# A change to a kernel

A Trainium2 kernel in raw Bass for eight cores. Each change is traced through the code before it is run; then its result is given, and at the end why.

## The inputs

From the reference program:

~~~python
kernel_name = 'mk_seq_postln_d1_jaxref_1024_4c9ab9'
def setup_inputs(seed: int = 0):
    np.random.seed(seed)
    _w = jnp.asarray
    def _L0_attn_setup():
        import jax, jax.numpy as jnp
        import numpy as np
        import math
        B, T, C = (2, 2048, 1024)
        H, L = (16, 64)
        DH = C // H
        DHE = DH // 2
        THETA = 10000.0
        def _rope_cache(t, dim):
            inv_freq = 1.0 / THETA ** (jnp.arange(0, dim, 2, dtype=jnp.float32) / dim)
            freqs = jnp.arange(t, dtype=jnp.float32)[:, None] * inv_freq[None, :]
            emb = jnp.concatenate((freqs, freqs), axis=-1)
            return (jnp.cos(emb), jnp.sin(emb))
        def _apply_rope(x, cos, sin):
            x1 = x[..., 0::2]
            x2 = x[..., 1::2]
            rot = jnp.stack((-x2, x1), axis=-1).reshape(x.shape)
            return x * cos[None, None] + rot * sin[None, None]
        key = jax.random.key(seed)
        ks = jax.random.split(key, 10)
        s = 0.02
        return {'x': jax.random.normal(ks[0], (B, T, C), jnp.float32), 'Wq_down': jax.random.normal(ks[1], (C, H * L), jnp.float32) * s, 'Wk_down': jax.random.normal(ks[2], (C, H * L), jnp.float32) * s, 'Wv_down': jax.random.normal(ks[3], (C, H * L), jnp.float32) * s, 'Wq_up_c': jax.random.normal(ks[4], (L, DHE), jnp.float32) * s, 'Wq_up_e': jax.random.normal(ks[5], (L, DHE), jnp.float32) * s, 'Wk_up_c': jax.random.normal(ks[6], (L, DHE), jnp.float32) * s, 'Wk_up_e': jax.random.normal(ks[7], (L, DHE), jnp.float32) * s, 'Wv_up': jax.random.normal(ks[8], (L, DH), jnp.float32) * s, 'Wc': jax.random.normal(ks[9], (C, C), jnp.float32) * s}
    _L0_attn_in = _L0_attn_setup()
    def _L0_ffn_setup():
        import jax, jax.numpy as jnp
        import numpy as np
        EMB_DIM = 1024
        HIDDEN = int(2 / 3 * 4 * EMB_DIM)
        NUM_EXPERTS = 8
        TOP_K = 2
        B, S = (4, 1024)
        key = jax.random.key(seed)
        ks = jax.random.split(key, 5)
        sc = 1.0 / np.sqrt(EMB_DIM)
        sh = 1.0 / np.sqrt(HIDDEN)
        return {'x': jax.random.normal(ks[0], (B, S, EMB_DIM), dtype=jnp.float32), 'Wg': jax.random.normal(ks[1], (NUM_EXPERTS, EMB_DIM), dtype=jnp.float32) * sc, 'W1': jax.random.normal(ks[2], (NUM_EXPERTS, HIDDEN, EMB_DIM), dtype=jnp.float32) * sc, 'W2': jax.random.normal(ks[3], (NUM_EXPERTS, HIDDEN, EMB_DIM), dtype=jnp.float32) * sc, 'W3': jax.random.normal(ks[4], (NUM_EXPERTS, EMB_DIM, HIDDEN), dtype=jnp.float32) * sh}
    _L0_ffn_in = _L0_ffn_setup()
    _d = {
        "L0_attn_x": _L0_attn_in["x"],
        "L0_attn_Wq_down": _L0_attn_in["Wq_down"],
        "L0_attn_Wk_down": _L0_attn_in["Wk_down"],
        "L0_attn_Wv_down": _L0_attn_in["Wv_down"],
        "L0_attn_Wq_up_c": _L0_attn_in["Wq_up_c"],
        "L0_attn_Wq_up_e": _L0_attn_in["Wq_up_e"],
        "L0_attn_Wk_up_c": _L0_attn_in["Wk_up_c"],
        "L0_attn_Wk_up_e": _L0_attn_in["Wk_up_e"],
        "L0_attn_Wv_up": _L0_attn_in["Wv_up"],
        "L0_attn_Wc": _L0_attn_in["Wc"],
        "L0_ffn_Wg": _L0_ffn_in["Wg"],
        "L0_ffn_W1": _L0_ffn_in["W1"],
        "L0_ffn_W2": _L0_ffn_in["W2"],
        "L0_ffn_W3": _L0_ffn_in["W3"],
    }
    _x0 = _d["L0_attn_x"]
    _d["L0_attn_x"] = jax.random.normal(jax.random.fold_in(jax.random.key(seed), 1), (8, 2048, 1024), dtype=_x0.dtype)
    del _x0
    return _d
~~~

## The kernel

This version passes the check below. Parts that the changes do not touch are left out, as marked.

~~~python
import numpy as np
import concourse.bass as bass
import concourse.mybir as mybir
from concourse.bass_utils import run_bass_kernel_spmd
from contextlib import ExitStack
F32 = mybir.dt.float32
I32 = mybir.dt.int32
BF16 = mybir.dt.bfloat16
AX = mybir.AxisListType.X
ALU = mybir.AluOpType
AF = mybir.ActivationFunctionType
T = 2048
C = 1024
NCT = 8
NH = 16
NPAIR = 8
NTB = 16
NE = 8
NHT = 22
HIDP = 2816
EPS = 1e-5
SCALE = 0.125
CAP = 576
HALF = CAP // 2
CTILES = (128, 128, 128, 128, 64)
NCTL = len(CTILES)
ROWS = 2048
BIG = 4096
RING = 16
OVB = 4
ROOT = float(0x5f3759df)
NU = 32
NW = 64
FOLDS = [(0, 0), (1, 0), (2, 0), (2, 1), (2, 2), (2, 3), (0, 1), (1, 1),
# ... lines 35 to 38 left out
PAIR_SWAP = [i ^ 1 for i in range(32)]
def steps_of(u):
    return 4 * (u // 8 + 1)
# ... lines 42 to 44 left out
NSTEP = STEP0[-1]
def where(g):
    u = 0
    while STEP0[u + 1] <= g:
        u += 1
    return u, g - STEP0[u]
def low(u, kc):
    return max(0, kc - 4 * (u // 8)) * 128
def first_jobs():
    out = [("F", f, h) for f in (0, 1) for h in range(2)] + [("Q", 0, 0), ("K", 0, 0)]
    out += [("F", f, h) for f in range(2, 6) for h in range(2)]
    out += [("V", 0, i) for i in range(4)]
    out += [("F", f, h) for f in (6, 7) for h in range(2)] + [("Q", 1, 0), ("K", 1, 0)]
    return out
def second_jobs():
    return [("F", f, h) for f in range(8, NF0) for h in range(2)]
def output_jobs(w):
    out = []
    if 0 <= w < NW // 2:
        out.append(("W", w, 0))
    if w >= 4 and w % 2 == 0 and (w - 4) // 2 < NTB:
        out.append(("G", (w - 4) // 2, 0))
    if w in (12, 20):
        out.append(("P", (w - 12) // 8, 0))
    if 0 <= w - 2 < NW // 2:
        out.append(("X", w - 2, 0))
    return out
def unit_jobs(u):
    tc, p = u // 8, u % 8
    out = []
    if tc == 0 and p + 2 < NPAIR:
        out += [("F", f, h) for f in (NF0 + 2 * p, NF0 + 2 * p + 1) for h in range(2)]
    if u + 2 < NU:
        out += [("Q", u + 2, 0), ("K", u + 2, 0)]
    if p < 4:
        out.append(("V", 2 * tc + 1, p))
    elif tc < 3:
        out.append(("V", 2 * tc + 2, p - 4))
    return out + output_jobs(u - 8)
BATCHES = [(0, 4), (4, 4), (8, 4), (12, 3), (15, 1)]
NQ = len(BATCHES)
LAST_OF = {t0 + n - 1: q for q, (t0, n) in enumerate(BATCHES)}
LAST_JOBS = [("G", 10, 0), ("W", 24, 0), ("W", 25, 0), ("W", 26, 0), ("X", 22, 0),
             ("X", 23, 0), ("W", 27, 0), ("G", 11, 0), ("W", 28, 0), ("W", 29, 0),
             ("X", 24, 0), ("X", 25, 0), ("W", 30, 0), ("G", 12, 0), ("W", 31, 0),
             ("X", 26, 0), ("X", 27, 0), ("G", 13, 0), ("P", 2, 0), ("X", 28, 0),
             ("X", 29, 0), ("G", 14, 0), ("X", 30, 0), ("X", 31, 0), ("P", 3, 0),
             ("G", 15, 0), ("P", 4, 0), ("N", 0, 0)]
JOBS = {}
BANK = {}
BEFORE = {}
EMPTIED = {}
ORDER = first_jobs() + second_jobs()
for _u in range(NU):
    ORDER += unit_jobs(_u)
_n = {"D": 0, "A": 0}
_in = {}
for _i, _k in enumerate(ORDER + LAST_JOBS):
    _e = "A" if _k[0] in "FVX" else "D"
    _n[_e] += 1
    JOBS[_k] = _i
    EMPTIED[_k] = (_e, _n[_e])
    BANK[_k] = 6 + _i % 2 if _i < len(ORDER) else (_i - len(ORDER)) % 8
    BEFORE[_k] = _in[BANK[_k]] if BANK[_k] in _in else None
    _in[BANK[_k]] = _k
def halves(key):
    return 2 if key[0] in "QKVW" else 1
def chunk_table(u):
    parts = [(k, h) for k in unit_jobs(u) for h in range(halves(k))]
    n = steps_of(u)
    m = len(parts)
    return [parts[s * m // n:(s + 1) * m // n] for s in range(n)]
def _host_consts():
    theta = 10000.0
    inv = 1.0 / theta ** (np.arange(0, 32, 2, dtype=np.float64) / 32.0)
    tt = np.arange(T, dtype=np.float64)[:, None] * inv[None, :]
    emb = np.concatenate([tt, tt], axis=1)
    sign = np.where(np.arange(32) % 2 == 0, -1.0, 1.0)[:, None]
    cs = np.zeros((2, 128, T), dtype=np.float32)
    for base in (0, 64):
        cs[0, base:base + 32, :] = 1.0
        cs[0, base + 32:base + 64, :] = np.cos(emb).T
        cs[1, base + 32:base + 64, :] = np.sin(emb).T * sign
    return np.ascontiguousarray(cs.reshape(2, 128, 4, 512).transpose(2, 1, 0, 3))
def _route_consts():
    rc = np.zeros((128, 16 + 32 + 128), dtype=np.float32)
    rc[:, 0:16] = np.arange(16)[None, :] * 128 + np.arange(128)[:, None]
    rc[:, 16:48] = np.tile(8.0 - np.arange(8), 4)[None, :]
    rc[:, 48:176] = np.triu(np.ones((128, 128)), 1)
    return rc
def build():
    nc = bass.Bass("TRN2", target_bir_lowering=False)
    x_d = nc.dram_tensor("x", [T, C], F32, kind="ExternalInput").ap()
    xT_d = nc.dram_tensor("xT", [C, T], F32, kind="ExternalInput").ap()
    wt_d = [nc.dram_tensor(n, [C, C], F32, kind="ExternalInput").ap()
            for n in ("wqT", "wkT", "wvT")]
    wc_d = nc.dram_tensor("wc", [C, C], F32, kind="ExternalInput").ap()
    bd_d = nc.dram_tensor("bd", [128, 3, 128], F32, kind="ExternalInput").ap()
    wgT_d = nc.dram_tensor("wgT", [C, NE], F32, kind="ExternalInput").ap()
    w12_d = nc.dram_tensor("w12", [NE, NHT, 128, NCT * 256], F32,
                           kind="ExternalInput").ap()
    w12l_d = nc.dram_tensor("w12l", [NE, 128, NCT * 128], F32, kind="ExternalInput").ap()
    w3_d = nc.dram_tensor("w3", [NE, NHT, 128, C], F32, kind="ExternalInput").ap()
    cs_d = nc.dram_tensor("cs", [4, 128, 2, 512], F32, kind="ExternalInput").ap()
    rc_d = nc.dram_tensor("rc", [128, 176], F32, kind="ExternalInput").ap()
    out_d = nc.dram_tensor("out", [T, C], F32, kind="ExternalOutput").ap()
    acc_d = nc.dram_tensor("acc", [T, C], F32, kind="Internal").ap()
    keep_d = nc.dram_tensor("keep", [T, C], F32, kind="Internal").ap()
    xb_d = nc.dram_tensor("xb", [T, C], BF16, kind="Internal").ap()
    meta_d = nc.dram_tensor("meta", [NE * ROWS, 4], I32, kind="Internal").ap()
    es = ExitStack()
    def sem(name):
        return es.enter_context(nc.semaphore(name))
    def at(name, shape, dt, offset):
        return nc.alloc_sbuf_tensor_at(name, shape, dt, offset=offset)
    pS = es.enter_context(nc.psum_tensor("pS", [128, 2048], F32))
    px = [es.enter_context(nc.psum_tensor(f"px{i}", [128, 512], F32))
          for i in range(4)]
    def bank(b, rows=slice(0, 128), lo=0, hi=512):
        if b < 4:
            return pS[rows, b * 512 + lo:b * 512 + hi]
        return px[b - 4][rows, lo:hi]
    def spare(key):
        return BANK[key]
    place = [16512]
    def small(name, shape, dt, width):
        o = place[0]
        place[0] = o + -(-width // 32) * 32
        return at(name, shape, dt, o)
    ident_bf = small("ident_bf", [128, 128], BF16, 256)
    ones_bf = small("ones_bf", [128, 128], BF16, 256)
    cshift = small("cshift", [128, 2], F32, 8)
    nmean = small("nmean", [128, 2], F32, 8)
    rc = small("rc_s", [128, 48], F32, 192)
    stats = small("stats", [128, 2, 2, 6], F32, 96)
    mv = small("mv", [128, 2, 2], F32, 16)
    rstd = small("rstd", [128, 2], F32, 8)
    nmr = small("nmr", [128, 2], F32, 8)
    var = small("var", [128, 2], F32, 8)
    hvar = small("hvar", [128, 2], F32, 8)
    seed = small("seed", [128, 2], I32, 8)
    nt = small("nt", [128, 2], F32, 8)
    ohb = small("ohb", [128, 4, 8], BF16, 64)
    runf = small("runf", [128, 8], F32, 32)
# ... lines 189 to 213 left out
    KT = at("KT", [128, NPAIR, T], BF16, oK)
    V = at("V", [128, NTB, C], BF16, oK + 32768)
# ... lines 216 to 218 left out
    x1b = at("x1b", [128, 2, C], BF16, oR + 40960)
    P = at("P", [128, 4, 2, 512], BF16, oR + 45056)
    QT = at("QT", [128, 3, 512], BF16, oR + 53248)
# ... lines 222 to 226 left out
    def early(name, shape, dt, width):
        o = gap[0]
        gap[0] = o + -(-width // 32) * 32
        return at(name, shape, dt, o)
# ... lines 231 to 276 left out
    s_fill = sem("s_fill")
    s_xr = [sem(f"s_xr{i}") for i in range(2)]
    s_res = sem("s_res")
    s_ln = sem("s_ln")
    s_rs = sem("s_rs")
    s_x1 = sem("s_x1")
    s_xs = [sem(f"s_xs{i}") for i in range(2)]
    s_ch = sem("s_ch")
    s_ge = sem("s_ge")
    s_pl = sem("s_pl")
    s_ms = sem("s_ms")
    s_fl = sem("s_fl")
    s_z = sem("s_z")
# ... lines 290 to 306 left out
    def bc8(ap, n):
        return ap.rearrange("p (j o) -> p j o", o=1).to_broadcast([128, n, 8])
    def rows_of(tb):
        return xlast[:, tb - 14, :] if tb >= 14 else xres[:, tb % 2, :]
    def scores_psum(g):
        o = 1024 * (g % 2)
        return pS[:, o:o + 1024].rearrange("p (h n) -> p h n", h=2)
    def third_psum(k, h):
        rows = CTILES[k % NCTL]
        if rows == 64:
            return bank(4 + 2 * (k % 2), slice(64 * h, 64 * h + 64))
        return bank(4 + 2 * (k % 2) + h)
    def done(key):
        return JOBS[key] + 1
    def emptied_by_dve(key):
        assert EMPTIED[key][0] == "D"
        return EMPTIED[key][1]
    def emptied_by_act(key):
        assert EMPTIED[key][0] == "A"
        return EMPTIED[key][1]
    masked = []
    for g in range(NSTEP):
        u, kc = where(g)
        masked.append((masked[-1] if masked else 0) + (kc >= 4 * (u // 8)))
    IOA = bass.IndirectOffsetOnAxis
    last_token = nc.gpsimd.to_reg(T - 1)
    last_row = nc.gpsimd.to_reg(NE * ROWS - 1)
    with nc.Block() as block:
        @block.gpsimd
        def _(g):
            g.dma_start(out=bd[:], in_=bd_d).then_inc(s_bd, 16)
            def x_load(tc):
                if tc >= 2:
                    g.wait_ge(s_job, max(done(("K", 8 * (tc - 2) + 7, 0)),
                                         done(("V", 2 * (tc - 2) + 1, 3))))
                g.dma_start(out=xT[:, tc % 2, :, :],
                            in_=xT_d[:, tc * 512:(tc + 1) * 512].rearrange(
                                "(c p) t -> p c t", p=128)).then_inc(s_xT[tc % 2], 16)
            def raw_load(f):
                m, p = FOLDS[f]
                if f >= 8:
                    g.wait_ge(s_job, done(("F", f - 8, 1)))
                g.dma_start(out=raw[:, f % 8, :], in_=wt_d[m][p * 128:(p + 1) * 128, :]
                            ).then_inc(s_raw[f % 8], 16)
# ... lines 351 to 353 left out
            g.memset(cshift[:, 0:1], -20.0)
            g.memset(cshift[:, 1:2], EPS).then_inc(s_const, 1)
            for f in range(2, 8):
                raw_load(f)
# ... lines 358 to 379 left out
            def w12_load(j):
                if j >= RING:
                    g.wait_ge(s_h2, j - RING + 1)
                e, ht = j // NHT, j % NHT
                tile = w12s[:, j % RING].rearrange("p ct m h -> p (ct m h)")
                if ht == NHT - 1:
                    g.dma_start(out=tile[:, 0:NCT * 128], in_=w12l_d[e]
                                ).then_inc(s_w12[j % RING], 16)
                else:
                    g.dma_start(out=tile, in_=w12_d[e, ht]).then_inc(s_w12[j % RING], 16)
            def w3_load(e, ht):
                if e > 0 and ht == 0:
                    g.wait_ge(s_w3, NCTL * e)
                g.dma_start(out=w3s[:, ht, :], in_=w3_d[e, ht]
                            ).then_inc(s_w3l[ht // 11], 16)
            def scatter_meta(q):
                t0, n = BATCHES[q]
                if q == 0:
                    g.wait_ge(s_fill, 16)
                g.wait_ge(s_pl, 7 * (q + 1))
                for tb in range(t0, t0 + n):
                    for c in range(2):
                        g.indirect_dma_start(
                            out=meta_d, out_offset=IOA(ap=slot[:, tb, c:c + 1], axis=0),
                            in_=mrow[:, tb, c, :], in_offset=None,
                            bounds_check=last_row, oob_is_err=False
                        ).then_inc(s_ms, 16)
            for u in range(NU):
# ... lines 408 to 411 left out
                if u == 3:
                    g.dma_start(out=wcb[:], in_=wc_d.rearrange("(ct p) f -> p ct f", p=128)
                                ).then_inc(s_wc, 16)
                if p == 7 and tc < 2:
                    x_load(tc + 2)
                if u == 22:
                    scatter_meta(0)
                if u == 30:
                    scatter_meta(1)
                if tc == 3 and p < 7:
                    if p == 0:
                        g.wait_ge(s_job, done(("K", 24, 0)))
                        w12_load(0)
                    g.wait_ge(s_job, done(("K", 25 + p, 0)))
                    w12_load(p + 1)
                    if p == 5:
                        g.wait_ge(s_job, done(("V", 7, 3)))
                        for j in range(8, 12):
                            w12_load(j)
                if u == NU - 1:
                    g.wait_ge(s_job, done(("K", NU - 1, 0)))
                    for j in range(12, RING):
                        w12_load(j)
                for kc in range(4 * tc, steps_of(u)):
                    st = STEP0[u] + kc
                    lo = low(u, kc)
                    blk = P[:, st % 4, :, lo:lo + 128]
# ... lines 439 to 448 left out
            def x_gather(e):
                g.wait_ge(s_mt[e], 16 * 2)
                if e == 0:
                    g.wait_ge(s_z, NCTL)
                else:
                    g.wait_ge(s_tp, 2 * NCTL * e)
                for i, rows in enumerate(CTILES):
                    g.indirect_dma_start(
                        out=xrow[i][0:rows, :], out_offset=None, in_=xb_d,
                        in_offset=IOA(ap=mt[0:rows, e, i, 0:1], axis=0),
                        bounds_check=last_token, oob_is_err=False).then_inc(s_xg[i], 16)
            def acc_gather(e):
                if e > 0:
                    for i in range(3):
                        g.wait_ge(s_as[i], 16 * len(range(i, NCTL * e, 3)))
                for i, rows in enumerate(CTILES):
                    g.indirect_dma_start(
                        out=accg[0:rows, i, :], out_offset=None, in_=acc_d,
                        in_offset=IOA(ap=mt[0:rows, e, i, 0:1], axis=0),
                        bounds_check=last_token, oob_is_err=False).then_inc(s_ag, 16)
            for i in range(2):
                g.wait_ge(s_xs[i], 16 * 3 * NTB // 2)
            x_gather(0)
            g.wait_ge(s_job, done(("X", NW // 2 - 1, 0)))
            g.memset(accg[:], 0.0).then_inc(s_z, 1)
            for ht in range(NHT):
                w3_load(0, ht)
            g.wait_ge(s_z, NCTL + 2)
            acc_gather(0)
            def acc_scatter(e, i):
                k, rows = e * NCTL + i, CTILES[i]
                g.wait_ge(s_r, k + 1)
                g.indirect_dma_start(
                    out=acc_d, out_offset=IOA(ap=mt[0:rows, e, i, 1:2], axis=0),
                    in_=rb[0:rows, k % 3, :], in_offset=None,
                    bounds_check=last_token, oob_is_err=False).then_inc(s_as[k % 3], 16)
            def out_scatter(e, i):
                k, rows = e * NCTL + i, CTILES[i]
                g.wait_ge(s_y, k + 1)
                g.indirect_dma_start(
                    out=out_d, out_offset=IOA(ap=mt[0:rows, e, i, 2:3], axis=0),
                    in_=yb[0:rows, k % 2, :], in_offset=None,
                    bounds_check=last_token, oob_is_err=False).then_inc(s_os[k % 2], 16)
# ... lines 492 to 512 left out
        def _(s):
            def cs_load(tc):
                if tc >= 2:
                    s.wait_ge(s_rp, 4 * 8 * (tc - 1))
                s.dma_start(out=cs[:, tc % 2, :, :], in_=cs_d[tc]
                            ).then_inc(s_cs[tc % 2], 16)
# ... lines 519 to 521 left out
            cs_load(2)
            def x_rows(tb):
                s.dma_start(out=rows_of(tb), in_=x_d[tb * 128:(tb + 1) * 128, :]
                            ).then_inc(s_xr[tb % 2], 16)
            s.wait_ge(s_job, done(("F", len(FOLDS) - 1, 1)))
            x_rows(0)
            x_rows(1)
            for tb in range(NTB):
                rows = slice(tb * 128, (tb + 1) * 128)
                s.wait_ge(s_x1, 2 * tb + 1)
                s.dma_start(out=xb_d[rows, :], in_=x1b[:, tb % 2, :]
                            ).then_inc(s_xs[tb % 2], 16)
                s.wait_ge(s_x1, 2 * tb + 2)
                for dst in (acc_d, keep_d):
                    s.dma_start(out=dst[rows, :], in_=rows_of(tb)
                                ).then_inc(s_xs[tb % 2], 16)
                if tb == 1:
                    cs_load(3)
                if tb + 2 < 14:
                    s.wait_ge(s_xs[tb % 2], 16 * 3 * (tb // 2 + 1))
                    x_rows(tb + 2)
                if tb == 10:
                    s.wait_ge(s_rp, 4 * NU)
                if tb == 10 or tb == 11:
                    s.wait_ge(s_xr[tb % 2], 16 * 7)
                    x_rows(tb + 4)
            s.wait_ge(s_ms, 16 * 2 * NTB)
            for e in range(NE):
                s.dma_start(out=mt[:, e, 0:4, :],
                            in_=meta_d[e * ROWS:e * ROWS + 512, :].rearrange(
                                "(i p) c -> p i c", p=128)).then_inc(s_mt[e], 16)
                s.dma_start(out=mt[0:64, e, 4, :],
                            in_=meta_d[e * ROWS + 512:e * ROWS + CAP, :]
                            ).then_inc(s_mt[e], 16)
        @block.tensor
        def _(t):
            def spare_free(key):
                if BEFORE[key] is not None:
                    who, count = EMPTIED[BEFORE[key]]
                    t.wait_ge(s_jD if who == "D" else s_jA, count)
            def fold(key):
                _, f, h = key
                m, p = FOLDS[f]
                if h == 0:
                    t.wait_ge(s_raw[f % 8], 16 * (f // 8 + 1))
                spare_free(key)
                for ci in range(4):
                    ct = 4 * h + ci
                    mm = t.matmul(bank(spare(key), lo=ci * 128, hi=ci * 128 + 128),
                                  lhsT=raw[:, f % 8, ct * 128:(ct + 1) * 128],
                                  rhs=bd[:, m, :], start=True, stop=True)
                mm.then_inc(s_job, 1)
            def project(key, half):
# ... lines 575 to 577 left out
                if half == 0:
                    spare_free(key)
                    t.wait_ge(s_jA, emptied_by_act(("F", FOLDS.index((m, p)), 1)))
                    t.wait_ge(s_xT[tc % 2], 16 * (tc // 2 + 1))
                for ct in range(4 * half, 4 * half + 4):
# ... lines 583 to 615 left out
                if half == 1:
                    mm.then_inc(s_job, 1)
            def transposed(key):
                _, x, _ = key
                tb, h = x // 2, x % 2
                spare_free(key)
                t.wait_ge(s_x1, 2 * tb + 1)
                for ci in range(4):
                    ct = 4 * h + ci
                    mm = t.matmul(bank(spare(key), lo=ci * 128, hi=ci * 128 + 128),
                                  lhsT=x1b[:, tb % 2, ct * 128:(ct + 1) * 128],
                                  rhs=ident_bf[:], start=True, stop=True)
                mm.then_inc(s_job, 1)
            def gates(key):
                tb = key[1]
                spare_free(key)
                t.wait_ge(s_jA, emptied_by_act(("X", 2 * tb + 1, 0)))
                for ct in range(NCT):
                    mm = t.matmul(bank(spare(key), hi=8), lhsT=x1T[:, ct, :],
                                  rhs=wgb[:, ct, :], start=(ct == 0),
                                  stop=(ct == NCT - 1))
                mm.then_inc(s_job, 1)
# ... lines 638 to 651 left out
            def count(key):
                spare_free(key)
                t.wait_ge(s_pl, 7 * NQ)
                t.matmul(bank(spare(key), hi=8), lhsT=ones_bf[:], rhs=runb[:], start=True,
                         stop=True).then_inc(s_job, 1)
# ... lines 657 to 734 left out
            t.wait_ge(s_E, NSTEP)
            t.wait_ge(s_yc, NU)
            t.wait_ge(s_lz, NU)
            for key in LAST_JOBS:
                for half in range(halves(key)):
# ... lines 740 to 759 left out
            def last_tile(e):
                j = e * NHT + NHT - 1
                t.wait_ge(s_w12[j % RING], 16 * (j // RING + 1))
                t.wait_ge(s_s1, j)
                tile = w12s[:, j % RING].rearrange("p ct m h -> p (ct m h)")
                for ct in range(NCT):
                    for h in range(2):
                        mm = t.matmul(bank(h, hi=HALF),
                                      lhsT=tile[:, ct * 128:(ct + 1) * 128],
                                      rhs=xg[:, e % 2, ct, h * HALF:(h + 1) * HALF],
                                      start=(ct == 0), stop=(ct == NCT - 1))
                mm.then_inc(s_h2, 1)
# ... lines 772 to 819 left out
        def _(v):
            def scale_and_bias(done, o, p, b):
                c = slice(b, b + 1)
                v.wait_ge(done, o)
                v.tensor_scalar_add(var[p, c], mv[p, b, 1:2], EPS).then_inc(done, 1)
                v.wait_ge(done, o + 1)
                v.tensor_scalar(seed[p, c], var[p, c].bitcast(I32), 1, None,
                                op0=ALU.logical_shift_right).then_inc(done, 1)
                v.tensor_scalar_mul(hvar[p, c], var[p, c], -0.5).then_inc(done, 1)
                v.wait_ge(done, o + 3)
                v.tensor_scalar(rstd[p, c].bitcast(I32), seed[p, c], -1.0, ROOT,
# ... lines 831 to 844 left out
            def rotate(key):
                kind, u, _ = key
                tc, p = u // 8, u % 8
                r = 2 * u + "QK".index(kind)
                b = bank(spare(key))
                v.wait_ge(s_job, done(key))
                v.wait_ge(s_cs[tc % 2], 16 * (tc // 2 + 1))
                if r > 0:
                    v.wait_ge(s_rp, 2 * r)
                v.tensor_mul(rt1[:], b, cs[:, tc % 2, 0, :])
                v.stream_shuffle(rt2[:], b, PAIR_SWAP).then_inc(s_jD, 1)
                v.wait_ge(s_jD, emptied_by_dve(key))
                v.tensor_mul(rt2[:], rt2[:], cs[:, tc % 2, 1, :]).then_inc(s_rp, 1)
                v.wait_ge(s_rp, 2 * r + 1)
                if kind == "K":
                    dst = KT[:, p, tc * 512:(tc + 1) * 512]
                else:
                    dst = QT[:, u % 3, :]
                    if u >= 3:
                        v.wait_ge(s_S, STEP0[u - 2])
                v.tensor_add(dst, rt1[:], rt2[:]).then_inc(s_rp, 1)
            def take_y(u):
                v.wait_ge(s_AV, STEP0[u + 1])
                if u == 0:
                    v.wait_ge(s_fill, 16)
                else:
                    v.wait_ge(s_nrm, u)
                v.tensor_copy(ysb[:], bank(4)).then_inc(s_yc, 1)
            def scale_y(u):
                tc, p = u // 8, u % 8
                v.wait_ge(s_yc, u + 1)
                v.wait_ge(s_rz, u + 1)
                if p == 0 and tc == 1:
                    v.wait_ge(s_job, done(("F", len(FOLDS) - 1, 1)))
                if p == 0 and tc >= 2:
                    v.wait_ge(s_job, done(("W", 8 * (tc - 2) + 7, 0)))
                v.tensor_mul(yT[:, tc % 2, p, :], ysb[:], rsum[:]).then_inc(s_nrm, 1)
            def residual(key):
                _, w, _ = key
                tb, fh = w // 2, w % 2
                b = tb % 2
                x = rows_of(tb)
                c = slice(fh * 512, fh * 512 + 512)
                v.wait_ge(s_job, done(key))
                if fh == 0:
                    v.wait_ge(s_xr[b], 16 * (tb // 2 + 1))
                v.tensor_add(x[:, c], bank(spare(key)), x[:, c]).then_inc(s_jD, 1)
                if fh == 1:
                    o = 3 * tb
                    v.wait_ge(s_jD, emptied_by_dve(key))
                    if tb >= 2:
                        v.wait_ge(s_x1, 2 * tb - 2)
                    v.bn_stats(stats[:, b, 0, :], x[:, 0:512])
                    v.bn_stats(stats[:, b, 1, :], x[:, 512:1024]).then_inc(s_ln, 1)
                    v.wait_ge(s_ln, o + 1)
                    v.bn_aggr(mv[:, b, :], stats[:, b, :, :]).then_inc(s_ln, 1)
                    v.wait_ge(s_ln, o + 2)
                    v.tensor_scalar_mul(nmean[:, b:b + 1], mv[:, b, 0:1], -1.0
                                        ).then_inc(s_ln, 1)
            def choose(q):
                t0, n = BATCHES[q]
                o = 15 * q
                rr = rc[:, 16:16 + 8 * n].rearrange("p (j e) -> p j e", e=8)
                v.wait_ge(s_jD, emptied_by_dve(("G", t0 + n - 1, 0)))
                v.reduce_max(m1[:, 0:n], lg[:, 0:n, :], axis=AX).then_inc(s_ch, 1)
                v.wait_ge(s_ch, o + 1)
                v.tensor_tensor(eq[:, 0:n, :], lg[:, 0:n, :], bc8(m1[:, 0:n], n), op=ALU.is_ge).then_inc(s_ch, 1)
                v.wait_ge(s_ch, o + 2)
                v.tensor_mul(wt[:, 0:n, :], eq[:, 0:n, :], rr).then_inc(s_ch, 1)
                v.wait_ge(s_ch, o + 3)
                v.reduce_max(k1[:, 0:n], wt[:, 0:n, :], axis=AX).then_inc(s_ch, 1)
                v.wait_ge(s_ch, o + 4)
                v.tensor_tensor(oh1[:, 0:n, :], wt[:, 0:n, :], bc8(k1[:, 0:n], n), op=ALU.is_equal
                                ).then_inc(s_ch, 1)
                v.wait_ge(s_ch, o + 5)
                v.scalar_tensor_tensor(lg2[:, 0:n, :], in0=oh1[:, 0:n, :], scalar=-1e30, in1=lg[:, 0:n, :],
                                       op0=ALU.mult, op1=ALU.add).then_inc(s_ch, 1)
                v.wait_ge(s_ch, o + 6)
                v.reduce_max(m2[:, 0:n], lg2[:, 0:n, :], axis=AX).then_inc(s_ch, 1)
                v.wait_ge(s_ch, o + 7)
                v.tensor_tensor(eq[:, 0:n, :], lg2[:, 0:n, :], bc8(m2[:, 0:n], n), op=ALU.is_ge).then_inc(s_ch, 1)
                v.wait_ge(s_ch, o + 8)
                v.tensor_mul(wt[:, 0:n, :], eq[:, 0:n, :], rr).then_inc(s_ch, 1)
                v.wait_ge(s_ch, o + 9)
                v.reduce_max(k2[:, 0:n], wt[:, 0:n, :], axis=AX).then_inc(s_ch, 1)
                v.wait_ge(s_ch, o + 10)
                v.tensor_tensor(oh2[:, 0:n, :], wt[:, 0:n, :], bc8(k2[:, 0:n], n), op=ALU.is_equal
                                ).then_inc(s_ch, 1)
                v.wait_ge(s_ch, o + 11)
                v.tensor_sub(gd[:, 0:n], m2[:, 0:n], m1[:, 0:n]).then_inc(s_ch, 1)
                v.tensor_add(ohb[:, 0:n, :], oh1[:, 0:n, :], oh2[:, 0:n, :]).then_inc(s_ch, 1)
                v.tensor_tensor(lo1[:, 0:n], k1[:, 0:n], k2[:, 0:n], op=ALU.is_gt).then_inc(s_ch, 1)
                v.wait_ge(s_ch, o + 14)
                v.scalar_tensor_tensor(ra[:, 0:n], in0=lo1[:, 0:n], scalar=float(BIG),
                                       in1=rc[:, t0:t0 + n], op0=ALU.mult,
                                       op1=ALU.add).then_inc(s_ch, 1)
# ... lines 941 to 978 left out
            def logits(key):
                tb = key[1]
                q = [i for i, (t0, n) in enumerate(BATCHES) if t0 <= tb < t0 + n][0]
                v.wait_ge(s_job, done(key))
                if tb == BATCHES[q][0] and q > 0:
                    v.wait_ge(s_ch, 15 * q)
                v.tensor_copy(lg[:, tb - BATCHES[q][0], :], bank(spare(key), hi=8)
                              ).then_inc(s_jD, 1)
# ... lines 987 to 990 left out
            for key in first_jobs():
                if key[0] in "QK":
                    rotate(key)
            for u in range(NU):
                if u > 0:
                    take_y(u - 1)
                if u in (19, 27):
                    choose((u - 19) // 8)
                for key in unit_jobs(u):
                    if key[0] in "QK":
                        rotate(key)
                    if key[0] == "Q":
                        if u > 0:
                            scale_y(u - 1)
                    elif key[0] == "W":
                        if u + 2 >= NU:
                            scale_y(u - 1)
                        residual(key)
                    elif key[0] == "G":
                        logits(key)
                    elif key[0] == "P":
                        place_tokens(key[1])
            take_y(NU - 1)
            scale_y(NU - 1)
            for key in LAST_JOBS:
                if key[0] == "W":
                    residual(key)
                elif key[0] == "G":
                    logits(key)
                    if key[1] in LAST_OF:
                        choose(LAST_OF[key[1]])
                elif key[0] == "P":
                    place_tokens(key[1])
# ... lines 1024 to 1031 left out
            def gated(e, ht):
                j = e * NHT + ht
                v.wait_ge(s_s1, j + 1)
                v.wait_ge(s_h2, j + 1)
                if ht == 0 and e > 0:
                    v.wait_ge(s_w3, NCTL * e)
                p, o = (slice(0, 128), 1024) if ht < NHT - 1 else (slice(64, 128), 0)
                v.tensor_mul(hidden[p, ht, :].rearrange("p (b n) -> p b n", b=2),
                             s1b[p, j % 2, :].rearrange("p (b n) -> p b n", b=2),
                             pS[p, o:o + 1024].rearrange("p (b n) -> p b n", b=2)
                             [:, :, 0:HALF]).then_inc(s_hg, 1)
# ... lines 1043 to 1057 left out
            def moments(e, i):
                k, p = e * NCTL + i, slice(0, CTILES[i])
                b = k % 2
                v.wait_ge(s_r, k + 1)
                if k >= 2:
                    v.wait_ge(s_y, k - 1)
                v.bn_stats(stats[p, b, 0, :], rb[p, k % 3, 0:512])
                v.bn_stats(stats[p, b, 1, :], rb[p, k % 3, 512:1024]).then_inc(s_fs, 1)
                v.wait_ge(s_fs, 13 * k + 1)
                v.bn_aggr(mv[p, b, :], stats[p, b, :, :]).then_inc(s_fs, 1)
                scale_and_bias(s_fs, 13 * k + 2, p, b)
            for e in range(NE):
# ... lines 1070 to 1079 left out
        def _(a):
            def emptied(key):
                kind, i, h = key
                b = bank(spare(key))
                quarters = b.rearrange("p (c q) -> p c q", c=4)
                a.wait_ge(s_job, done(key))
                if kind == "F":
                    m, p = FOLDS[i]
                    if m < 2:
                        dst = wf[:, p, m, 4 * h:4 * h + 4, :]
                    else:
                        dst = wv[:, 4 * h:4 * h + 4, p * 128:(p + 1) * 128]
                    a.activation(dst, quarters, AF.Identity, scale=(SCALE, 1.0, 1.0)[m]
                                 ).then_inc(s_jA, 1)
                elif kind == "V":
                    tc, hh = i // 2, i % 2
                    a.activation(V[:, 4 * tc + h, hh * 512:(hh + 1) * 512], b, AF.Identity
                                 ).then_inc(s_jA, 1)
                else:
                    hx = i % 2
                    a.activation(x1T[:, 4 * hx:4 * hx + 4, :], quarters, AF.Identity
                                 ).then_inc(s_jA, 1)
            def log_sums(u):
                a.wait_ge(s_AV, STEP0[u + 1])
                if u > 0:
                    a.wait_ge(s_nrm, u)
                a.activation(rsum[:], bank(5), AF.Ln).then_inc(s_lz, 1)
            def invert_sums(u):
                a.wait_ge(s_lz, u + 1)
                a.activation(rsum[:], rsum[:], AF.Exp, scale=-1.0).then_inc(s_rz, 1)
            def normalized(tb):
                b = tb % 2
                c = slice(b, b + 1)
                x = rows_of(tb)
                a.wait_ge(s_ln, 3 * tb + 3)
                if tb >= 2:
                    a.wait_ge(s_xs[b], 16 * 3 * (tb // 2))
                    a.wait_ge(s_job, done(("X", 2 * (tb - 2) + 1, 0)))
                a.activation(var[:, c], mv[:, b, 1:2], AF.Ln, bias=cshift[:, 1:2]
                             ).then_inc(s_rs, 1)
                a.wait_ge(s_rs, 3 * tb + 1)
                a.activation(rstd[:, c], var[:, c], AF.Exp, scale=-0.5).then_inc(s_rs, 1)
                a.wait_ge(s_rs, 3 * tb + 2)
                a.activation(nmr[:, c], nmean[:, c], AF.Identity, scale=rstd[:, c]
                             ).then_inc(s_rs, 1)
                a.wait_ge(s_rs, 3 * tb + 3)
                a.activation(x1b[:, b, :], x, AF.Identity, bias=nmr[:, c],
                             scale=rstd[:, c]).then_inc(s_x1, 1)
                a.wait_ge(s_x1, 2 * tb + 1)
                a.activation(x, x, AF.Identity, bias=nmr[:, c], scale=rstd[:, c]
                             ).then_inc(s_x1, 1)
            def gate_exp(q):
                a.wait_ge(s_ch, 15 * q + 12)
                n = BATCHES[q][1]
                a.activation(gx[:, 0:n], gd[:, 0:n], AF.Exp).then_inc(s_ge, 1)
            def after_step(st):
                u, kc = where(st)
                for key, half in chunk_table(u)[kc]:
                    if key[0] in "FVX" and half == halves(key) - 1:
                        emptied(key)
            a.wait_ge(s_const, 1)
            a.activation(var[:, 0:1], cshift[:, 0:1], AF.Exp)
            for key in first_jobs() + second_jobs():
                if key[0] in "FV":
                    emptied(key)
            for st in range(NSTEP):
                u, kc = where(st)
                lo = low(u, kc)
                a.wait_ge(s_S, st + 1)
                if st >= 4:
                    a.wait_ge(s_AV, st - 3)
                a.activation(P[:, st % 4, :, lo:512], scores_psum(st)[:, :, lo:512],
                             AF.Exp, bias=cshift[:, 0:1]).then_inc(s_E, 1)
                if st >= 2:
                    after_step(st - 2)
                if kc == 1 and u > 0:
                    log_sums(u - 1)
                if kc == 2 and u > 0:
                    invert_sums(u - 1)
                if kc == 3:
                    w = u - 8
                    if w >= 2 and w % 2 == 0:
                        normalized((w - 2) // 2)
                    if w in (12, 20):
                        gate_exp((w - 12) // 8)
            after_step(NSTEP - 2)
            after_step(NSTEP - 1)
            log_sums(NU - 1)
            invert_sums(NU - 1)
            for key in LAST_JOBS:
                if key[0] == "X":
                    if key[1] % 2 == 0:
                        normalized(key[1] // 2)
                    emptied(key)
                if key in (("X", 27, 0), ("X", 31, 0)):
                    gate_exp(2 + (key[1] - 27) // 4)
            gate_exp(NQ - 1)
            def rows_copied(e, i):
                rows = CTILES[i]
                n = e * NCTL + i
                for h in range(2):
                    a.wait_ge(s_tp, 2 * n + h + 1)
                    a.activation(xg[:, e % 2, 4 * h:4 * h + 4, i * 128:i * 128 + rows],
                                 bank(4 + 2 * (i % 2) + h, hi=4 * rows).rearrange(
                                     "p (c q) -> p c q", c=4),
                                 AF.Identity).then_inc(s_xc, 1)
            def silu(e, ht):
                j = e * NHT + ht
                if ht < NHT - 1:
                    a.wait_ge(s_h1, (NHT - 1) * e + ht + 1)
                    p, p1 = slice(0, 128), slice(0, 128)
                else:
                    a.wait_ge(s_h2, j + 1)
                    p, p1 = slice(64, 128), slice(0, 64)
# ... lines 1194 to 1198 left out
            def out_rows(e, i):
                k, p = e * NCTL + i, slice(0, CTILES[i])
                b = k % 2
                a.wait_ge(s_fs, 13 * k + 13)
                if k >= 2:
                    a.wait_ge(s_os[b], 16 * (k // 2))
                a.activation(yb[p, b, :], rb[p, k % 3, :], AF.Identity,
                             bias=nmr[p, b:b + 1], scale=rstd[p, b:b + 1]
                             ).then_inc(s_y, 1)
# ... lines 1208 to 1222 left out
    def landed(n):
        nc.sync.wait_ge(s_gen, 16 * n)
        nc.sync.sem_clear(s_gen)
        nc.all_engine_barrier()
    def landed_gpsimd(n):
        nc.gpsimd.wait_ge(s_geg, 16 * n)
        nc.gpsimd.dma_reset(range(s_geg.num, s_geg.num + 1))
        nc.gpsimd.sem_clear(s_geg)
        nc.all_engine_barrier()
# ... lines 1232 to 1349 left out
_CACHE = {}
def kernel(**inputs):
    def A(name):
        return np.ascontiguousarray(np.asarray(inputs[name], dtype=np.float32))
# ... lines 1354 to 1369 left out
    rows = np.concatenate([np.arange(2688), 2752 + np.arange(42)])
# ... lines 1371 to 1397 left out
~~~

## The check

Each version is built for the chip and then run in the instruction-level simulator with its race detector on. The run must end, and the outputs must be finite and agree with the reference within bounds. A version can fail by a data race, a semaphore race, a deadlock, NaN or inf, wrong values, a read of memory that it has not written, or a refusal by the build. The simulator fills memory that was never written with NaN and refuses most reads of bytes that still belong to an earlier tile.

## Change 1, to the kernel above

~~~diff
--- before.py
+++ after.py
@@ -69,9 +69,30 @@
     if 0 <= w - 2 < NW // 2:
         out.append(("X", w - 2, 0))
     return out
+THIRD_QUARTER = [
+    [("W", 16, 0), ("G", 6, 0), ("W", 17, 0), ("X", 14, 0)],
+    [("W", 18, 0), ("W", 19, 0), ("X", 15, 0), ("X", 16, 0)],
+    [("G", 7, 0), ("W", 20, 0), ("W", 21, 0), ("X", 17, 0), ("X", 18, 0)],
+    [("G", 8, 0), ("W", 22, 0), ("W", 23, 0), ("X", 19, 0), ("X", 20, 0)],
+    [("P", 1, 0), ("G", 9, 0), ("X", 21, 0), ("X", 22, 0)],
+    [("G", 10, 0), ("X", 23, 0)],
+    [("G", 11, 0)],
+    [("P", 2, 0)],
+]
+NORM_UNIT = {}
+for _tb in range(8):
+    NORM_UNIT[2 * _tb + 10] = _tb
+for _tb in range(8, 12):
+    NORM_UNIT[_tb + 17] = _tb
 def unit_jobs(u):
     tc, p = u // 8, u % 8
     out = []
+    if tc == 3:
+        if u + 2 < NU:
+            out += [("Q", u + 2, 0), ("K", u + 2, 0)]
+        if p < 4:
+            out.append(("V", 2 * tc + 1, p))
+        return out + THIRD_QUARTER[p]
     if tc == 0 and p + 2 < NPAIR:
         out += [("F", f, h) for f in (NF0 + 2 * p, NF0 + 2 * p + 1) for h in range(2)]
     if u + 2 < NU:
@@ -84,12 +105,15 @@
 BATCHES = [(0, 4), (4, 4), (8, 4), (12, 3), (15, 1)]
 NQ = len(BATCHES)
 LAST_OF = {t0 + n - 1: q for q, (t0, n) in enumerate(BATCHES)}
-LAST_JOBS = [("G", 10, 0), ("W", 24, 0), ("W", 25, 0), ("W", 26, 0), ("X", 22, 0),
-             ("X", 23, 0), ("W", 27, 0), ("G", 11, 0), ("W", 28, 0), ("W", 29, 0),
-             ("X", 24, 0), ("X", 25, 0), ("W", 30, 0), ("G", 12, 0), ("W", 31, 0),
-             ("X", 26, 0), ("X", 27, 0), ("G", 13, 0), ("P", 2, 0), ("X", 28, 0),
+LAST_JOBS = [("W", 24, 0), ("W", 25, 0), ("W", 26, 0), ("W", 27, 0), ("X", 24, 0),
+             ("X", 25, 0), ("W", 28, 0), ("W", 29, 0), ("G", 12, 0), ("X", 26, 0),
+             ("X", 27, 0), ("W", 30, 0), ("W", 31, 0), ("G", 13, 0), ("X", 28, 0),
              ("X", 29, 0), ("G", 14, 0), ("X", 30, 0), ("X", 31, 0), ("P", 3, 0),
              ("G", 15, 0), ("P", 4, 0), ("N", 0, 0)]
+def rounded(tb):
+    return 2 * tb + 1 if tb < 12 else 24 + tb - 11
+def kept(tb):
+    return 2 * tb + 2 if tb < 12 else 28 + tb - 11
 JOBS = {}
 BANK = {}
 BEFORE = {}
@@ -178,8 +202,8 @@
     rc = small("rc_s", [128, 48], F32, 192)
     stats = small("stats", [128, 2, 2, 6], F32, 96)
     mv = small("mv", [128, 2, 2], F32, 16)
-    rstd = small("rstd", [128, 2], F32, 8)
-    nmr = small("nmr", [128, 2], F32, 8)
+    rstd = small("rstd", [128, 4], F32, 16)
+    nmr = small("nmr", [128, 4], F32, 16)
     var = small("var", [128, 2], F32, 8)
     hvar = small("hvar", [128, 2], F32, 8)
     seed = small("seed", [128, 2], I32, 8)
@@ -280,6 +304,7 @@
     s_ln = sem("s_ln")
     s_rs = sem("s_rs")
     s_x1 = sem("s_x1")
+    s_xb = [sem(f"s_xb{i}") for i in range(2)]
     s_xs = [sem(f"s_xs{i}") for i in range(2)]
     s_ch = sem("s_ch")
     s_ge = sem("s_ge")
@@ -416,7 +441,7 @@
                     x_load(tc + 2)
                 if u == 22:
                     scatter_meta(0)
-                if u == 30:
+                if u == 29:
                     scatter_meta(1)
                 if tc == 3 and p < 7:
                     if p == 0:
@@ -467,9 +492,11 @@
                         in_offset=IOA(ap=mt[0:rows, e, i, 0:1], axis=0),
                         bounds_check=last_token, oob_is_err=False).then_inc(s_ag, 16)
             for i in range(2):
-                g.wait_ge(s_xs[i], 16 * 3 * NTB // 2)
+                g.wait_ge(s_xb[i], 16 * NTB // 2)
             x_gather(0)
             g.wait_ge(s_job, done(("X", NW // 2 - 1, 0)))
+            for i in range(2):
+                g.wait_ge(s_xs[i], 16 * 2 * NTB // 2)
             g.memset(accg[:], 0.0).then_inc(s_z, 1)
             for ht in range(NHT):
                 w3_load(0, ht)
@@ -526,25 +553,31 @@
             s.wait_ge(s_job, done(("F", len(FOLDS) - 1, 1)))
             x_rows(0)
             x_rows(1)
-            for tb in range(NTB):
-                rows = slice(tb * 128, (tb + 1) * 128)
-                s.wait_ge(s_x1, 2 * tb + 1)
-                s.dma_start(out=xb_d[rows, :], in_=x1b[:, tb % 2, :]
-                            ).then_inc(s_xs[tb % 2], 16)
-                s.wait_ge(s_x1, 2 * tb + 2)
+            def store_rounded(tb):
+                s.wait_ge(s_x1, rounded(tb))
+                s.dma_start(out=xb_d[tb * 128:(tb + 1) * 128, :], in_=x1b[:, tb % 2, :]
+                            ).then_inc(s_xb[tb % 2], 16)
+            def store_kept(tb):
+                s.wait_ge(s_x1, kept(tb))
                 for dst in (acc_d, keep_d):
-                    s.dma_start(out=dst[rows, :], in_=rows_of(tb)
+                    s.dma_start(out=dst[tb * 128:(tb + 1) * 128, :], in_=rows_of(tb)
                                 ).then_inc(s_xs[tb % 2], 16)
+            for tb in range(12):
+                store_rounded(tb)
+                store_kept(tb)
                 if tb == 1:
                     cs_load(3)
-                if tb + 2 < 14:
-                    s.wait_ge(s_xs[tb % 2], 16 * 3 * (tb // 2 + 1))
-                    x_rows(tb + 2)
+                s.wait_ge(s_xs[tb % 2], 16 * 2 * (tb // 2 + 1))
+                x_rows(tb + 2)
                 if tb == 10:
                     s.wait_ge(s_rp, 4 * NU)
                 if tb == 10 or tb == 11:
                     s.wait_ge(s_xr[tb % 2], 16 * 7)
                     x_rows(tb + 4)
+            for tb in range(12, NTB):
+                store_rounded(tb)
+            for tb in range(12, NTB):
+                store_kept(tb)
             s.wait_ge(s_ms, 16 * 2 * NTB)
             for e in range(NE):
                 s.dma_start(out=mt[:, e, 0:4, :],
@@ -619,7 +652,7 @@
                 _, x, _ = key
                 tb, h = x // 2, x % 2
                 spare_free(key)
-                t.wait_ge(s_x1, 2 * tb + 1)
+                t.wait_ge(s_x1, rounded(tb))
                 for ci in range(4):
                     ct = 4 * h + ci
                     mm = t.matmul(bank(spare(key), lo=ci * 128, hi=ci * 128 + 128),
@@ -893,7 +926,7 @@
                     o = 3 * tb
                     v.wait_ge(s_jD, emptied_by_dve(key))
                     if tb >= 2:
-                        v.wait_ge(s_x1, 2 * tb - 2)
+                        v.wait_ge(s_x1, rounded(tb - 2))
                     v.bn_stats(stats[:, b, 0, :], x[:, 0:512])
                     v.bn_stats(stats[:, b, 1, :], x[:, 512:1024]).then_inc(s_ln, 1)
                     v.wait_ge(s_ln, o + 1)
@@ -994,8 +1027,8 @@
             for u in range(NU):
                 if u > 0:
                     take_y(u - 1)
-                if u in (19, 27):
-                    choose((u - 19) // 8)
+                if u in (19, 27, 31):
+                    choose((19, 27, 31).index(u))
                 for key in unit_jobs(u):
                     if key[0] in "QK":
                         rotate(key)
@@ -1107,25 +1140,27 @@
             def invert_sums(u):
                 a.wait_ge(s_lz, u + 1)
                 a.activation(rsum[:], rsum[:], AF.Exp, scale=-1.0).then_inc(s_rz, 1)
-            def normalized(tb):
-                b = tb % 2
-                c = slice(b, b + 1)
-                x = rows_of(tb)
+            def x1_rounded(tb):
+                b, c = tb % 2, slice(tb % 4, tb % 4 + 1)
+                cb = slice(b, b + 1)
                 a.wait_ge(s_ln, 3 * tb + 3)
                 if tb >= 2:
-                    a.wait_ge(s_xs[b], 16 * 3 * (tb // 2))
+                    a.wait_ge(s_xb[b], 16 * (tb // 2))
                     a.wait_ge(s_job, done(("X", 2 * (tb - 2) + 1, 0)))
-                a.activation(var[:, c], mv[:, b, 1:2], AF.Ln, bias=cshift[:, 1:2]
+                a.activation(var[:, cb], mv[:, b, 1:2], AF.Ln, bias=cshift[:, 1:2]
                              ).then_inc(s_rs, 1)
                 a.wait_ge(s_rs, 3 * tb + 1)
-                a.activation(rstd[:, c], var[:, c], AF.Exp, scale=-0.5).then_inc(s_rs, 1)
+                a.activation(rstd[:, c], var[:, cb], AF.Exp, scale=-0.5).then_inc(s_rs, 1)
                 a.wait_ge(s_rs, 3 * tb + 2)
-                a.activation(nmr[:, c], nmean[:, c], AF.Identity, scale=rstd[:, c]
+                a.activation(nmr[:, c], nmean[:, cb], AF.Identity, scale=rstd[:, c]
                              ).then_inc(s_rs, 1)
                 a.wait_ge(s_rs, 3 * tb + 3)
-                a.activation(x1b[:, b, :], x, AF.Identity, bias=nmr[:, c],
+                a.activation(x1b[:, b, :], rows_of(tb), AF.Identity, bias=nmr[:, c],
                              scale=rstd[:, c]).then_inc(s_x1, 1)
-                a.wait_ge(s_x1, 2 * tb + 1)
+            def x1_kept(tb):
+                c = slice(tb % 4, tb % 4 + 1)
+                x = rows_of(tb)
+                a.wait_ge(s_x1, rounded(tb))
                 a.activation(x, x, AF.Identity, bias=nmr[:, c], scale=rstd[:, c]
                              ).then_inc(s_x1, 1)
             def gate_exp(q):
@@ -1157,11 +1192,13 @@
                 if kc == 2 and u > 0:
                     invert_sums(u - 1)
                 if kc == 3:
-                    w = u - 8
-                    if w >= 2 and w % 2 == 0:
-                        normalized((w - 2) // 2)
-                    if w in (12, 20):
-                        gate_exp((w - 12) // 8)
+                    if u in NORM_UNIT:
+                        x1_rounded(NORM_UNIT[u])
+                        x1_kept(NORM_UNIT[u])
+                    if u in (20, 28):
+                        gate_exp((u - 20) // 8)
+                if kc == 8 and u == NU - 1:
+                    gate_exp(2)
             after_step(NSTEP - 2)
             after_step(NSTEP - 1)
             log_sums(NU - 1)
@@ -1169,11 +1206,13 @@
             for key in LAST_JOBS:
                 if key[0] == "X":
                     if key[1] % 2 == 0:
-                        normalized(key[1] // 2)
+                        x1_rounded(key[1] // 2)
                     emptied(key)
-                if key in (("X", 27, 0), ("X", 31, 0)):
-                    gate_exp(2 + (key[1] - 27) // 4)
-            gate_exp(NQ - 1)
+            for q in range(3, NQ):
+                gate_exp(q)
+                if q == 3:
+                    for tb in range(12, NTB):
+                        x1_kept(tb)
             def rows_copied(e, i):
                 rows = CTILES[i]
                 n = e * NCTL + i
~~~

### Trace

1. The hunks, in order.
 - `THIRD_QUARTER`, `NORM_UNIT`, `unit_jobs`: the job lists of units 24 to 31 are rewritten, so banks 6/7 and the `EMPTIED` counts follow new indices.
 - `LAST_JOBS`: starts at W24. `rounded` and `kept` give new `s_x1` values.
 - `rstd`, `nmr`: four columns. New semaphores `s_xb[0..1]`.
 - GpSimd: `scatter_meta(1)` at u=29; `x_gather(0)` waits on `s_xb`, and `s_xs` is awaited before the `accg` memset.
 - Sync: stores split into `store_rounded` and `store_kept`.
 - PE: `transposed` waits `rounded(tb)`.
 - DVE: `residual` waits `rounded(tb-2)`; `choose(2)` at u=31.
 - ACT: `normalized` is split; kept rows 12..15 come after `gate_exp(3)`; `gate_exp(2)` moves to u=31, kc=8.

2. Space for the wider columns. `small` advances by `-(-width // 32) * 32`; 8 and 16 both give 32 bytes, so no later address moves.

3. `s_x1` arithmetic. For tb<12, ACT issues rounded then kept: tb=0 gives 1 and 2, tb=5 gives 11 and 12, tb=11 gives 23 and 24. Then rounded 12..15 give 25..28, and kept 12..15 give 29..32. The functions return `24 + tb - 11` = 25 for 12 and `28 + tb - 11` = 29 for 12. All agree.

4. Do the store semaphores count right? `s_xb[b]` gets 16 per block, and `x1_rounded(tb)` waits `16 * (tb // 2)`: tb=2 waits 16 (block 0), tb=14 waits 112 (blocks 0,2,..,12, seven stores). `s_xs[b]` gets 32 per block; Sync waits `16 * 2 * (tb // 2 + 1)`: 32 at tb=0, 192 at tb=10. GpSimd waits 8*16=128 on `s_xb` and 256 on `s_xs`, the totals. In the loop x_rows(13) is the last inner load, with 14 and 15 added at tb 10 and 11, as `s_xr` 112 = seven loads requires. These close.

5. Can the four-column `rstd` be overwritten before a deferred kept pass? Blocks 12..15 use columns 0..3, all distinct. Block 12 reuses block 8's column; `s_ln` 39 comes from `residual` of block 12, which waited `rounded(10)` = 21, past `kept(8)` = 18. `mv` and `nmean` are only read by `x1_rounded`, so the weaker DVE wait still covers them.

6. Does the norm schedule get its inputs? Block 8 runs at u=25, kc=3, with W17 in unit 24. Block 11 runs at u=28, with W23 in unit 27. X16 in unit 25: twelve chunks over sixteen steps put index 11 at kc=15, after the norm at kc=3. No cycle here.

7. Is `x1T` still intact when gates read it? `emptied` writes `x1T[:, 4 * hx:4 * hx + 4, :]` with `hx = i % 2`, so X14 and X16 share the lower half. The old order was W18, G7, X16. Now unit 25 ends `("X", 15, 0), ("X", 16, 0)`, and unit 26 runs Q28, K28, V(7,2), G7. Banks alternate, so K28's `spare_free` waits until ACT emptied X16. G7's matmuls therefore read block 8 in channels 0..3 and block 7 in channels 4..7. That is an ordered, wrong read: finite but wrong routing logits for block 7. G8 after X18, G9 after X20 and G10 after X22 suffer the same. G11 in unit 30 follows X22 and X23 only and is right. This is a fault of values, seen only if the run reaches the end.

8. Do the DVE units keep every `scale_y`? The loop reads:
 `if key[0] == "Q": if u > 0: scale_y(u - 1)` and `elif key[0] == "W": if u + 2 >= NU: scale_y(u - 1)`.
 - Unit 1: Q3 is present, so `scale_y(0)` runs.
 - Unit 24: Q26 is present, so `scale_y(23)` runs before W16. PE's W16 comes after Q26 in its order, so this is served.
 - Unit 29: `u + 2 < NU` holds (31 < 32), Q31 is present, `scale_y(28)` runs. `s_nrm` is now 29.
 - Unit 30: 32 < 32 fails, so no Q; p=6, so no V; the list is `THIRD_QUARTER[6] = [("G", 11, 0)]`. No Q and no W, so `scale_y(29)` is never issued.
 - Unit 31: the list is `[("P", 2, 0)]`. `scale_y(30)` is never issued either.
 In the old code units 30 and 31 held W22 and W23, which carried those two calls. The diff leaves this branch of the DVE loop unchanged.

9. Who waits for the missing increments? At u=30, `take_y(29)` waits `s_nrm` 29, which is met. At u=31 DVE starts with `take_y(30)`: `v.wait_ge(s_nrm, u)` with u=30, while the counter stays at 29. The only printed increment of `s_nrm` is in `scale_y`, run by DVE itself, and the later `scale_y(NU - 1)` lies behind this wait. DVE stops. ACT stops too: at u=31, kc=1, `log_sums(30)` waits `s_nrm` 30. Nothing in the printed code outside DVE supplies it.

10. Could something else fail before unit 31? `choose(1)` at u=27 follows G7 in unit 26, and G8's `logits` waits `s_ch` 30 after it. P1 in unit 28 follows `gate_exp(1)` at u=28, kc=3. `scatter_meta(1)` at u=29 waits `s_pl` 14, from P1. `yT` slot 1 for tc=3 is first written after W15, awaited by `scale_y(24)`. X17 follows G7 on PE, whose matmuls complete in program order by the Trainium skill's TensorE page, so ACT's write for X17 follows that read. No unordered pair appears. The left-out bodies of `place_tokens` and the zeroing of `xrow` do not bear on this wait; whether `xrow` overlaps the kept rows cannot be told from the printed lines.

11. Weighing. Two faults stand. The `x1T` overwrite gives wrong logits but needs a finished run to be seen. The missing `scale_y(29)` and `scale_y(30)` hold `s_nrm` at 29 against a wait for 30 on every schedule, so DVE and ACT should stop in unit 31, before any output comparison. The forecast is a deadlock.

Verdict before the run: it deadlocks (chance of passing: 2 in 100).

### Result

The version deadlocked.

~~~text
DeadlockException: Deadlock detected!
simulate(): machine quiescent with 5 timeline(s) still parked — deadlock:
  Core 0: DVE waits for an instruction of its own.
  The program has branches, so an instruction said to be still to come may never run.
  Core 0: DVE is stuck at I-15581 (EventSemaphore, just before kernel.py:905): s_nrm (Sem126) is 29 and must be >= 30. DVE I-15645 (TensorTensor, kernel.py:914) would add 1, but comes 64 instructions after this wait, on the same engine.
  Core 0: ACT is stuck at I-19063 (EventSemaphore, just before kernel.py:1139): s_nrm (Sem126) is 29 and must be >= 30. DVE I-15645 (TensorTensor, kernel.py:914) would add 1, but comes 64 instructions after I-15581, where DVE is stuck.
  Core 0: SP is stuck at I-1409 (EventSemaphore, just before kernel.py:558): s_x1 (Sem135) is 24 and must be >= 25. ACT I-19125 (Activation, kernel.py:1158) would add 1, but comes 62 instructions after I-19063, where ACT is stuck; 7 more instructions would add to it.
  Core 0: PL is stuck at I-482 (EventSemaphore, just before kernel.py:465): s_E (Sem120) is 306 and must be >= 317. ACT I-19067 (Activation, kernel.py:1186) would add 1, but comes 4 instructions after I-19063, where ACT is stuck; 13 more instructions would add to it.
  Core 0: PE is stuck at I-5872 (EventSemaphore, just before kernel.py:737): s_yc (Sem123) is 30 and must be >= 31. DVE I-15582 (TensorCopy, kernel.py:905) would add 1, but comes 1 instruction after I-15581, where DVE is stuck; 1 more instruction would add to it.
~~~

## Trying a fix

Steps 8 and 9 found it: `s_nrm` 29 against 30 holds DVE at `take_y(30)` and ACT at `log_sums(30)`. Repair: `scale_y(u - 1)` in units 30 and 31 independent of W jobs. Step 7's overwritten `x1T` must go too: each G before the next block's X.

~~~diff
--- before.py
+++ after.py
@@ -72,9 +72,9 @@
 THIRD_QUARTER = [
     [("W", 16, 0), ("G", 6, 0), ("W", 17, 0), ("X", 14, 0)],
-    [("W", 18, 0), ("W", 19, 0), ("X", 15, 0), ("X", 16, 0)],
-    [("G", 7, 0), ("W", 20, 0), ("W", 21, 0), ("X", 17, 0), ("X", 18, 0)],
-    [("G", 8, 0), ("W", 22, 0), ("W", 23, 0), ("X", 19, 0), ("X", 20, 0)],
-    [("P", 1, 0), ("G", 9, 0), ("X", 21, 0), ("X", 22, 0)],
-    [("G", 10, 0), ("X", 23, 0)],
+    [("W", 18, 0), ("W", 19, 0), ("X", 15, 0)],
+    [("G", 7, 0), ("W", 20, 0), ("W", 21, 0), ("X", 16, 0), ("X", 17, 0)],
+    [("G", 8, 0), ("W", 22, 0), ("W", 23, 0), ("X", 18, 0), ("X", 19, 0)],
+    [("P", 1, 0), ("G", 9, 0), ("X", 20, 0), ("X", 21, 0)],
+    [("G", 10, 0), ("X", 22, 0), ("X", 23, 0)],
     [("G", 11, 0)],
     [("P", 2, 0)],
@@ -1030,4 +1030,6 @@
                 if u in (19, 27, 31):
                     choose((19, 27, 31).index(u))
+                if u + 2 >= NU:
+                    scale_y(u - 1)
                 for key in unit_jobs(u):
                     if key[0] in "QK":
@@ -1037,6 +1039,4 @@
                             scale_y(u - 1)
                     elif key[0] == "W":
-                        if u + 2 >= NU:
-                            scale_y(u - 1)
                         residual(key)
                     elif key[0] == "G":
~~~

Units 30 and 31 now each call `scale_y(u - 1)`, fed by `invert_sums` at kc=2, so `s_nrm` reaches 31 in the loop and 32 after it. G7 to G10 now precede the X jobs that overwrite their `x1T` half, and X17 and X19 still finish before blocks 10 and 11 are normalized. The first hang hid everything later: whether `xrow` overlaps kept rows, or a left-out line expects the old `s_xs` totals, remains the main risk. Chance of passing: 77 in 100.

The patched version passed the check.

The pass confirms that with `scale_y(29)` and `scale_y(30)` issued, no wait is left unmet, and that the early `x_gather(0)` and the `s_xs` totals hold in the simulator (not run on a chip). The patch cures the fault. It moves X16, X18, X20 and X22 one unit later and keeps the rest of change 1. The two repairs ran together, so neither is proven alone. By the printed code the calls could also stand before `choose` (not run).

## Why change 1 failed

The deciding rule comes from the code and the message: an in-order engine cannot pass a wait for a count that only its own later instructions can complete. The increment that the message names, I-15645, is that of `scale_y(31)`; the two calls that should have come before it were never issued. Before the change, W22 and W23 in units 30 and 31 carried the two calls.

The second fault has its own rule: a semaphore order that puts a read after an overwrite removes the race, not the wrong value. G followed by the next block's X protected `x1T` before.

A chip would hang too (not run). The Trainium skill's hang-debugging page lists unsatisfiable semaphore waits as a cause of hangs.

The trace in hindsight. The cause is the one forecast: step 8 found the missing calls, step 9 the wait that they leave unmet. The message confirms the count and both blocked engines. Step 5 says too much where it has `mv` read by `x1_rounded` only: `scale_and_bias`, called from `moments`, reads it too. That read comes after the last `residual` in DVE's order, so the conclusion of step 5 stands.

Step 7's second fault is in the failing code, but no run shows it there, since the deadlock came before any output was compared. The patched version mends it with the first, so its pass does not show what that fault alone would have done.

Step 10 left open whether `xrow` overlaps the kept rows. The patched version keeps the early `x_gather(0)` as change 1 wrote it and passes, so the simulator found no fault there; the left-out lines still do not show where `xrow` lies.

To carry over. When a job list is rescheduled, check every call in the consuming loops that hangs on a job kind, for each unit that loses that kind, and recount the semaphore it raises. Also recheck the order of jobs sharing a buffer, such as the G and X jobs on `x1T`.
